# A change to a kernel

A Trainium2 kernel in raw Bass for eight cores. Each change is traced through the code before it is run; then its result is given, and at the end why.

## The inputs

From the reference program:

~~~python
kernel_name = 'mk_cond_seq_d4_seqx_r4_36b2bd'
~~~

The reference program's inputs, by name, type and shape, before any split over the cores:

~~~text
x: float32 [64, 64, 256]
cond_256: float32 [64, 64]
L0_cond_norm_w: float32 [256, 64]
L0_cond_up_w: float32 [2048, 256]
L0_cond_down_w: float32 [256, 1024]
L1_cond_attn_gamma_w: float32 [256, 64]
L1_cond_attn_beta_w: float32 [256, 64]
L1_cond_W_q: float32 [256, 256]
L1_cond_W_k: float32 [256, 256]
L1_cond_W_v: float32 [256, 256]
L1_cond_W_o: float32 [256, 256]
L1_cond_attn_alpha_w: float32 [256, 64]
L1_cond_ffn_gamma_w: float32 [256, 64]
L1_cond_ffn_beta_w: float32 [256, 64]
L1_cond_gate_w: float32 [1024, 256]
L1_cond_hidden_w: float32 [1024, 256]
L1_cond_out_w: float32 [256, 1024]
L1_cond_out_b: float32 [256]
L1_cond_ffn_alpha_w: float32 [256, 64]
L2_cond_weight: float32 [256]
L2_cond_bias: float32 [256]
L2_cond_lin_w: float32 [256, 64]
L2_cond_lin_b: float32 [256]
L3_cond_Wd: float32 [128, 256]
L3_cond_bd: float32 [128]
L3_cond_Wu: float32 [256, 128]
L3_cond_bu: float32 [256]
L3_cond_Wdd: float32 [32768, 64]
L3_cond_bdd: float32 [32768]
L3_cond_Wdu: float32 [32768, 64]
L3_cond_bdu: float32 [32768]
~~~

## The kernel

This version passes the check below. Parts that the changes do not touch are left out, as marked.

~~~python
from contextlib import ExitStack
import numpy as np
import concourse.bass as bass
from concourse import mybir
F32 = mybir.dt.float32
F32R = mybir.dt.float32r
BF16 = mybir.dt.bfloat16
I32 = mybir.dt.int32
ALU = mybir.AluOpType
ACT = mybir.ActivationFunctionType
P = 128
CORES = 8
BATCH, L, D = 64, 64, 256
# ... lines 14 to 17 left out
NB = BATCH // CORES
TOK = NB * L
DC = D // P
FC = FF // P
TILES = TOK // P
BLOCKS = 2
BT = TOK // BLOCKS
BS = NB // BLOCKS
QUARTERS = 4
QW = FF // QUARTERS
# ... lines 28 to 31 left out
PAIRS = NB // 2
MAGIC = 1.5 * 2.0 ** 23
SCORE_SCALE = (HEAD / D) ** 0.5
N_FA, N_BIAS, N_AA = range(3)
NAT = 3 * NB
# ... lines 37 to 39 left out
WARM_UP = (15, 3)
UP_01, UP_23, DOWN = range(3)
HYPER_PIECE = [3 + k for k in range(CHUNKS)]
def wait(eng, sem, value):
    if value > 0:
        eng.wait_ge(sem, value)
def three_pass(tensor, out, stationary, moving, start, stop):
    (s_hi, s_lo), (m_hi, m_lo) = stationary, moving
# ... lines 48 to 54 stand in the diff
    adapter = nc.dram_tensor("adapter_weights", (2 * NB, HYPER), F32, kind="Internal").ap()
    nat_dram = nc.dram_tensor("natural_rows", (NAT, D), F32, kind="Internal").ap()
    out_tiles = out.rearrange("(i p) d -> p i d", p=P)
    with ExitStack() as whole:
        def sem(name):
            return whole.enter_context(nc.semaphore(name))
        def sbuf(name, shape, dtype=F32, stack=whole):
            return stack.enter_context(nc.sbuf_tensor(name, shape, dtype))
        def bank(name):
            return whole.enter_context(nc.psum_tensor(name, [P, 512], F32))
        def shared(pad, *alternatives):
# ... lines 66 to 69 left out
            def room(shape, dtype):
                return -(-int(np.prod(shape[1:])) * (2 if dtype == BF16 else 4) // 32) * 32
            sbuf(pad, [P, max(sum(room(*t[1:]) for t in tensors) for tensors in alternatives) // 4])
            return made
        X = sbuf("X", [P, TILES, D])
        xn = sbuf("xn", [P, TILES, D])
# ... lines 76 to 82 left out
        CT = sbuf("CT", [P, 8, DC, NB])
# ... lines 84 to 86 left out
        sumsq = sbuf("sumsq", [P, TILES])
        rstd = sbuf("rstd", [P, TILES])
        mean_sq = sbuf("mean_sq", [P, TILES])
        minus_half = sbuf("minus_half", [P, 3])
        stats = sbuf("stats", [P, TILES, 6])
        moments = sbuf("moments", [P, TILES, 2])
# ... lines 93 to 99 left out
        v_bd = sbuf("v_bd", [P, NB, 2, HEAD, 8])
# ... lines 101 to 103 left out
        (ring,), (wd, wu) = shared(
            "ring_pad", [("ring", [P, SLOTS, PIECE], F32)], [("wd", [P, NB, D], F32), ("wu", [P, NB, D], F32)])
        (wa_hi, wa_lo), (km1, q1, o0, o1, hy_more, nat, nat_a), (base_in,) = shared(
            "up_pad",
            [(n, [P, QUARTERS, DC, 2 * QW], F32R) for n in ("wa_hi", "wa_lo")],
            [("km1", [P, 2, DC * BS, L], F32), ("q1", [P, DC * BS, 2, L], F32)]
            + [(n, [P, DC, BT], F32) for n in ("o0", "o1")] + [("hy_more", [P, 2, 2, 512], F32), ("nat", [P, TILES, 2, D], F32), ("nat_a", [P, TILES, D], F32)],
            [("base_in", [P, 4, D], F32)])
        (ones, ident_bf, absmax, q_step, q_inv, y_scale, part_max, abs_sum, w_scale, w_rec,
          gelu, quant, q_t, wd_q, _, condw_in, _, prod_01, a_hi, a_lo), (_, wc_raw), (wc_hi, wc_lo) = shared(
            "ffn_pad",
            [("ones", [P, P], F32), ("ident_bf", [P, P], BF16),
             *((n, [P, 8], F32) for n in ("absmax", "q_step", "q_inv", "y_scale")),
             ("part_max", [P, TILES, QUARTERS], F32), *((n, [P, 8], F32) for n in ("abs_sum", "w_scale", "w_rec")),
             ("gelu", [P, 3, QW], F32), ("quant", [P, 2, FF], BF16), ("q_t", [P, 2, FC, P], BF16), ("wd_q", [P, FC, D], BF16),
             ("after_weights", [P, 4 * D + 1016], F32),
             ("condw_in", [C, 7 * D], F32), ("after_condw", [P, D], F32), ("prod_01", [P, 2, FF], F32),
             ("a_hi", [P, TILES, DC, P], F32R), ("a_lo", [P, TILES, DC, P], F32R)],
            [("no_raw", [P, 3, PIECE], F32), ("wc_raw", [P, 3, PIECE], F32)],
            [("wc_hi", [P, 3, PIECE], F32R), ("wc_lo", [P, 3, PIECE], F32R)])
        (first, x_t1), (km0, prod_23), (act_hi, act_lo) = shared(
            "km_pad", [("first", [P, NB + P + DC * P], F32), ("x_t1", [P, DC, P], F32)],
            [("km0", [P, 2, DC * BS, L], F32), ("prod_23", [P, 2, FF], F32)],
            [(n, [P, FC, BT], F32R) for n in ("act_hi", "act_lo")])
        (q0, prob, prob_t), (silu, act_f, x_t, x_b, result, down) = shared(
# ... lines 129 to 133 left out
            + [("result", [P, TILES, D], F32), ("down", [P, 2, BT], F32)])
        km, q_half, attended = [km0, km1], [q0, q1], [o0, o1]
        prod = [prod_01[:, 0], prod_01[:, 1], prod_23[:, 0], prod_23[:, 1]]
        x_t_in = [first[:, NB + P:].rearrange("p (c t) -> p c t", c=DC), x_t1[:, :, :],
# ... lines 138 to 150 left out
        a_u = [bank_u0, bank_u1, bank_o]
# ... lines 152 to 159 left out
        ct_ps = bank_s[:, :].rearrange("p (w c j b) -> p w j c b", w=2, c=DC, j=4)[:, :, :, :, 0:NB]
        ct0_ps = [bank_p[:, 0:NB], bank_t[:, 0:NB]]
# ... lines 162 to 164 left out
        condw_ld, small_ld, base_ld, wb_ld = (
            sem(n) for n in ("condw_ld", "small_ld", "base_ld", "wb_ld"))
        x_ld = [sem(f"x_ld{g}") for g in range(BLOCKS)]
        first_ld, xt1_ld, xt_ld, up0_ld = sem("first_ld"), sem("xt1_ld"), sem("xt_ld"), sem("up0_ld")
        up_ld = [sem(f"up_ld{q}") for q in range(QUARTERS)]
        ffn_ld = [sem(f"ffn_ld{i}") for i in range(3)]
        ring_ld = [sem(f"ring_ld{s}") for s in range(SLOTS)]
        warm_zero, ident_made, ones_made, bd_ones_made, v_zero = (
# ... lines 173 to 179 stand in the diff
        sq_first, sq_made, sq_last = (sem(n) for n in ("sq_first", "sq_made", "sq_last"))
        half_made, mean_sq_made, rstd_made = sem("half_made"), sem("mean_sq_made"), sem("rstd_made")
        a_h_made, a_hi_made, a_lo_dve, a_lo_pool = (
# ... lines 183 to 189 stand in the diff
        n_xn_made, n_turned, n_hg_made, n_h_made, n_hi_made, n_lo_made = (
            sem("n_" + n) for n in ("xn_made", "turned", "hg_made", "h_made", "hi_made", "lo_made"))
        k_done, q_done, v_done, km_made, q_made, v_made = (
            sem("b_" + n) for n in ("k_done", "q_done", "v_done", "km_made", "q_made", "v_made"))
        score_done, max_done, shift_done, exp_done, p_turned, pt_made, pv_done = (
            sem("b_" + n) for n in ("score_done", "max_done", "shift_done", "exp_done", "p_turned", "pt_made", "pv_done"))
        recip_done, on_made, proj_done = sem("b_recip_done"), sem("b_on_made"), sem("b_proj_done")
        b_yt_made, b_resid_done = sem("b_yt_made"), sem("b_resid_done")
        c_up_done, silu_done, c_prod_done, act_hi_made, act_lo_made, c_y_done = (
            sem("c_" + n) for n in ("up_done", "silu_done", "prod_done", "act_hi_made", "act_lo_made", "y_done"))
        act_lo_last = sem("c_act_lo_last")
        lin_made = sem("nat_lin_made")
        cols_made, nat_turned, nat_rows_made, nat_st, nat_ld = (
            sem("nat_" + n) for n in ("cols_made", "turned", "rows_made", "st", "ld"))
        nat_a_ld, base_made = sem("nat_a_ld"), sem("base_made")
        c_bias_made, c_scaled, c_resid_done = sem("c_bias_made"), sem("c_scaled"), sem("c_resid_done")
        wd_ld, wu_ld = ([sem(f"{w}_ld{g}") for g in range(BLOCKS)] for w in ("wd", "wu"))
        c_used = sem("c_used")
        wd_made, wu_made, stats_done = sem("wd_made"), sem("wu_made"), sem("stats_done")
        d_xn_made, d_turned, d_xt_made, d_xb_made, d_down_done, d_relu_done, d_out_done, d_res_made, stored = (
            sem("d_" + n) for n in ("xn_made", "turned", "xt_made", "xb_made", "down_done", "relu_done", "out_done", "res_made",
# ... lines 211 to 215 left out
        def up_index(t, q):
            return 2 * QUARTERS * (t // 2) + 2 * q + t % 2
        def up_half(tensor, q, c):
            return tensor[:, q, c]
        def up_in(q, c):
            return slot_of(q // 2)[:, (q % 2) * 1024 + c * 512:(q % 2) * 1024 + (c + 1) * 512]
# ... lines 222 to 227 left out
        with nc.Block() as block:
            @block.sync
            def _(sp):
                def load(piece, source):
                    sp.dma_start(slot_of(piece), source).then_inc(ring_ld[piece % SLOTS], 16)
                def store_chunks(i):
                    sp.wait_ge(hy_made, 2 * i + 2)
                    for j in range(4):
                        rows = adapter[:, 2 * i * PIECE:(2 * i + 2) * PIECE].rearrange("r (k j n) -> r k j n", k=2, j=4)
                        sp.dma_start(rows[:, :, j], hy_rooms[i % HY_ROOMS][32 * j:32 * j + 2 * NB]).then_inc(hy_st[i % HY_ROOMS], 16)
                def load_hyper(k):
                    piece = HYPER_PIECE[k]
                    before = piece - SLOTS
# ... lines 241 to 247 stand in the diff
                        sp.wait_ge(wdq_made, 1)
                    else:
                        sp.wait_ge(hy_done, HYPER_PIECE.index(before) + 1)
                    load(piece, w_hyper[k])
                def load_ffn(i):
                    if i == 0:
                        sp.wait_ge(ct_rows_done, 1)
                    elif i == 1:
                        sp.wait_ge(quant_done, 2)
                    else:
                        sp.wait_ge(a_up_done, QUARTERS * TILES)
                    sp.dma_start(wc_raw[:, i], w_ffn[i]).then_inc(ffn_ld[i], 16)
                def load_x(g):
                    sp.dma_start(X[:, 2 * g:2 * g + 2], x[g]).then_inc(x_ld[g], 16)
                def load_up(q):
                    sp.dma_start(slot_of(q // 2)[:, (q % 2) * 1024:(q % 2 + 1) * 1024], w_up[q]).then_inc(up_ld[q], 16)
                sp.dma_start(first[:, :], first_in).then_inc(first_ld, 16)
                sp.dma_start(x_t1[:, :, :], x_turned_1).then_inc(xt1_ld, 16)
                load_x(0)
                for q in range(1, QUARTERS):
                    load_up(q)
                sp.dma_start(small[:, :], consts).then_inc(small_ld, 16)
                sp.dma_start(hb[1][:, :, :], x_turned).then_inc(xt_ld, 16)
                load_x(1)
                sp.dma_start(condw_in[:, :], cond_w).then_inc(condw_ld, 16)
# ... lines 273 to 275 left out
                sp.dma_start(wb[:, :, :, :].rearrange("p a c d -> p (a c d)"), w_attn).then_inc(wb_ld, 16)
# ... lines 277 to 287 left out
                for i in range(2, 6):
                    load_hyper(2 * i + 4)
                    if i == 3:
                        sp.wait_ge(nat_st, 16)
                        for s in range(2):
                            rows = nat_dram[(4 + s) * TILES:(5 + s) * TILES].rearrange("r d -> (r d)")
                            sp.dma_start(nat_a[s * L:(s + 1) * L].rearrange("p t d -> p (t d)"),
                                         rows.unsqueeze(0).to_broadcast([L, TILES * D])).then_inc(nat_a_ld, 16)
                    load_hyper(2 * i + 5)
                    store_chunks(i)
                sp.wait_ge(score_done, NB)
                sp.dma_start(base_in[:, :, :], w_base).then_inc(base_ld, 16)
                for s in range(2):
                    rows = nat_dram[s * 2 * TILES:(s + 1) * 2 * TILES].rearrange("r d -> (r d)")
                    sp.dma_start(nat[s * L:(s + 1) * L].rearrange("p t k d -> p (t k d)"),
                                 rows.unsqueeze(0).to_broadcast([L, TILES * 2 * D])).then_inc(nat_ld, 16)
                store_chunks(6)
                store_chunks(7)
                for i in range(HY_ROOMS):
                    sp.wait_ge(hy_st[i], 4 * 16 * (PAIRS_OF_CHUNKS // HY_ROOMS))
                for g in range(BLOCKS):
                    for part, (w, ld) in enumerate(((wd, wd_ld), (wu, wu_ld))):
                        rows = adapter[part * NB + g * BS:part * NB + (g + 1) * BS].rearrange("b (p f) -> p b f", p=P)
                        sp.dma_start(w[:, g * BS:(g + 1) * BS], rows).then_inc(ld[g], 16)
                for i in range(TILES):
                    sp.wait_ge(d_res_made, i + 1)
                    sp.dma_start(out_tiles[:, i], result[:, i]).then_inc(stored, 16)
                sp.wait_ge(stored, 16 * TILES)
            @block.gpsimd
            def _(pool):
# ... lines 318 to 323 left out
                pool.memset(minus_magic, -MAGIC).then_inc(half_made, 1)
# ... lines 325 to 343 left out
                def rsqrt_c(g):
                    pool.wait_ge(sq_made, TILES + g + 1)
# ... lines 346 to 358 left out
                def split_up(q):
                    for c in range(DC):
                        pool.wait_ge(up_hi_made, DC * q + c + 1)
                        pool.tensor_tensor(wa_lo[:, q, c], up_in(q, c), wa_hi[:, q, c].bitcast(F32), ALU.subtract).then_inc(up_lo_pool, 1)
                def split_a(t):
                    pool.wait_ge(a_hi_made, t + 1)
                    pool.tensor_tensor(a_lo[:, t], a_h[t % 2], a_hi[:, t].bitcast(F32), ALU.subtract).then_inc(a_lo_pool, 1)
                def natural_columns():
                    def columns(kind, c):
                        if kind == N_AA:
                            return nat_cols[:, c, 2 * NB:].rearrange("p (s t) -> p t s", s=2)
                        return nat_cols[:, c, 0:2 * NB].rearrange("p (s t k) -> p k t s", s=2, t=TILES)[:, kind]
# ... lines 371 to 375 left out
                        pool.tensor_scalar(CT[:, C_LIN, c], CT[:, C_LIN, c], l2_b[:, c:c + 1], l2_w[:, c:c + 1],
                                           ALU.add, ALU.mult).then_inc(lin_made, 1)
                    pool.tensor_tensor(l2_w2[:, :], l2_w, l2_w, ALU.mult).then_inc(lin_made, 1)
                    for c in range(DC):
                        pool.wait_ge(lin_made, DC + c + 1)
                        pool.tensor_scalar(CT[:, C_LIN, c], CT[:, C_LIN, c], l2_b[:, c:c + 1], None, ALU.add).then_inc(lin_made, 1)
                    for c in range(DC):
# ... lines 383 to 388 stand in the diff
                split_up(3)
                split_a(2)
                rsqrt_a(1)
                split_a(3)
                pool.memset(v_bd[:, :, :, :, :].rearrange("p a b c d -> p (a b c d)"), 0.0).then_inc(v_zero, 1)
                natural_columns()
                rsqrt_b(0)
                rsqrt_b(1)
                pool.wait_ge(n_h_made, BLOCKS)
                for i in range(3):
                    for half in range(2):
                        cols = slice(half * 1024, (half + 1) * 1024)
                        pool.wait_ge(ffn_hi_made, 2 * i + half + 1)
                        pool.tensor_tensor(wc_lo[:, i, cols], wc_raw[:, i, cols], wc_hi[:, i, cols].bitcast(F32),
                                           ALU.subtract).then_inc(ffn_lo_made, 1)
                rsqrt_c(0)
                def act_low(M):
                    m = M % FC
                    pool.wait_ge(act_hi_made, M + 1)
                    pool.tensor_tensor(act_lo[:, m], act_f[:, m % 2], act_hi[:, m].bitcast(F32), ALU.subtract).then_inc(act_lo_made, 1)
# ... lines 409 to 425 left out
            def _(act):
                act.dma_start(up_in(0, 0), w_up[0][:, 0:512]).then_inc(up0_ld, 16)
                act.dma_start(up_in(0, 1), w_up[0][:, 512:1024]).then_inc(up_ld[0], 16)
# ... lines 429 to 432 left out
                def up_high(q, c):
# ... lines 434 to 437 left out
                    act.activation(wa_hi[:, q, c], up_in(q, c), ACT.Identity).then_inc(up_hi_made, 1)
                def a_high(t):
                    act.wait_ge(a_h_made, DC * (t + 1))
                    act.activation(a_hi[:, t], a_h[t % 2], ACT.Identity).then_inc(a_hi_made, 1)
                def gelu_of(t, q):
                    n = up_index(t, q)
                    act.wait_ge(a_up_done, n + 1)
# ... lines 445 to 447 left out
                    act.activation(gelu[:, n % 3], a_u[n % 3][:, QW:2 * QW], ACT.Gelu, scale=rstd[:, t:t + 1]).then_inc(gelu_done, 1)
# ... lines 449 to 454 left out
                def quants(t):
                    act.wait_ge(round_done, t + 1)
                    wait(act, q_turned, t - 1)
                    if t == 0:
                        act.wait_ge(half_made, 2)
                    act.activation(quant[:, t % 2], prod[t], ACT.Identity, bias=minus_magic).then_inc(quant_done, 1)
                def quants_out(t):
                    act.wait_ge(q_turned, t + 1)
                    wait(act, a_down_done, t - 1)
                    act.activation(q_t[:, t % 2], turned_q.rearrange("p (b c) -> p b c", c=P), ACT.Identity).then_inc(qt_made, 1)
                def hyper_out(k):
                    act.wait_ge(hy_done, k + 1)
                    wait(act, hy_st[k // 2 % HY_ROOMS], 4 * 16 * (k // (2 * HY_ROOMS)))
                    act.activation(hy_rooms[k // 2 % HY_ROOMS][:, k % 2], bank_h[:, :], ACT.Copy, scale=0.1).then_inc(hy_made, 1)
                def ffn_high(i, half):
                    if i == half == 0:
                        act.wait_ge(a_resid_done, TILES)
                    act.wait_ge(ffn_ld[i], 16)
                    cols = slice(half * 1024, (half + 1) * 1024)
                    act.activation(wc_hi[:, i, cols], wc_raw[:, i, cols], ACT.Identity).then_inc(ffn_hi_made, 1)
                def norm_high(g):
                    act.wait_ge(n_h_made, BLOCKS + g + 1)
# ... lines 477 to 484 stand in the diff
                up_high(1, 0)
                up_high(1, 1)
                gelu_of(0, 0)
                gelu_of(1, 0)
                up_high(2, 0)
                up_high(2, 1)
                gelu_of(0, 1)
# ... lines 492 to 494 left out
                a_high(2)
                gelu_of(0, 2)
                a_high(3)
# ... lines 498 to 508 left out
                quants(0)
# ... lines 510 to 515 left out
                quants(1)
                quants_out(0)
                hyper_out(0)
# ... lines 519 to 527 left out
                hyper_out(1)
                gelu_of(3, 3)
                quants(2)
                hyper_out(2)
# ... lines 532 to 552 left out
                    act.activation(prob[:, b % 2], prob[:, b % 2], ACT.Exp).then_inc(exp_done, 1)
                def turned_out(b):
                    act.wait_ge(p_turned, b + 1)
                    wait(act, pv_done, b - 1)
                    act.activation(prob_t[:, b % 2], bank_p[:, :], ACT.Identity).then_inc(pt_made, 1)
                def squares_b(g):
                    act.wait_ge(b_resid_done, g + 1)
# ... lines 560 to 566 stand in the diff
                squares(2, sq_made)
                for b in range(NB):
                    if b == 3:
                        keys_out(1)
                    if b == 7:
                        squares_b(0)
                    if b >= 1:
                        turned_out(b - 1)
                    exponent(b)
                    if b == 0:
                        values_out(0)
                        act.wait_ge(a_resid_done, 4)
                        squares(3, sq_made)
# ... lines 580 to 586 stand in the diff
                        act.wait_ge(nat_rows_made, 1)
                        act.dma_start(nat_dram, nat_rows[0:NAT, :]).then_inc(nat_st, 16)
                    if b < 6:
                        ffn_high(*divmod(b, 2))
# ... lines 591 to 597 stand in the diff
                    wait(act, c_prod_done, M - 1)
                    act.activation(silu[:, m % 2], c_u[m % 2][:, 0:BT], ACT.Silu).then_inc(silu_done, 1)
                def act_high(g, m):
                    M = g * FC + m
                    act.wait_ge(c_prod_done, M + 1)
                    if M == BLOCKS * FC - 1:
                        act.wait_ge(c_y_done, DC)
                    else:
# ... lines 606 to 612 left out
                for g in range(BLOCKS):
                    for m in range(FC):
                        silu_of(g, m)
                        act_high(g, m)
                        if g == 0 and m in HYPER_AT_C:
                            hyper_out(HYPER_AT_C[m])
# ... lines 619 to 626 left out
                        act.wait_ge(d_xt_made, DC * T + c + 1)
                        act.activation(x_b[:, g, c, tok], x_t[:, g, c, tok], ACT.Identity, bias=b_up[:, c:c + 1]).then_inc(d_xb_made, 1)
                def results_out(T):
                    g, i = divmod(T, 2)
                    act.wait_ge(d_out_done, T + 1)
                    act.activation(result[:, T], d_out[g][i][:, 0:D], ACT.Copy).then_inc(d_res_made, 1)
                bias_up(0)
                bias_up(1)
# ... lines 635 to 643 stand in the diff
                results_out(3)
            @block.vector
            def _(dve):
                steps = [0]
                def step(ins):
                    steps[0] += 1
                    ins.then_inc(step_done, 1)
                    dve.wait_ge(step_done, steps[0])
                def split_up(q, c):
                    dve.wait_ge(up_hi_made, DC * q + c + 1)
                    dve.tensor_tensor(wa_lo[:, q, c], up_in(q, c), wa_hi[:, q, c].bitcast(F32), ALU.subtract).then_inc(up_lo_dve, 1)
                def a_scale(t):
                    if t == 0:
                        dve.wait_ge(first_ld, 16)
                        dve.wait_ge(ct0_done, 1)
                    elif t == 1:
                        dve.wait_ge(xt1_ld, 16)
                    elif t == 2:
                        dve.wait_ge(xt_ld, 16)
                    if t >= 2:
                        dve.wait_ge(a_hi_made, t - 1)
                        if t == 2:
                            dve.wait_ge(a_lo_dve, 1)
                        else:
                            dve.wait_ge(a_lo_pool, 1)
                    for c in range(DC):
                        dve.scalar_tensor_tensor(out=a_h[t % 2][:, c].rearrange("p (b l) -> p b l", l=L),
                                                 in0=ct0_ps[c][:, 2 * t:2 * t + 2].unsqueeze(2).to_broadcast([P, 2, L]), scalar=1.0,
                                                 in1=x_t_in[t][:, c].rearrange("p (b l) -> p b l", l=L),
                                                 op0=ALU.add, op1=ALU.mult).then_inc(a_h_made, 1)
                def gate(t, q):
                    n = up_index(t, q)
                    dve.wait_ge(gelu_done, n + 1)
                    dve.scalar_tensor_tensor(out=prod[t][:, q * QW:(q + 1) * QW], in0=a_u[n % 3][:, 0:QW], scalar=rstd[:, t:t + 1],
                                             in1=gelu[:, n % 3], op0=ALU.mult, op1=ALU.mult).then_inc(prod_done, 1)
                def largest(t, q):
                    n = up_index(t, q)
                    dve.wait_ge(prod_done, n + 1)
                    dve.tensor_reduce(part_max[:, t, q:q + 1], prod[t][:, q * QW:(q + 1) * QW], mybir.AxisListType.X, ALU.max,
                                      apply_absolute_value=True).then_inc(part_done, 1)
                def scale_back(t):
                    one = slice(t, t + 1)
                    dve.tensor_tensor(y_scale[:, one], q_step[:, one], w_scale[:, 0:1], ALU.mult).then_inc(y_scale_made, 1)
                def quantise(t):
                    one = slice(t, t + 1)
                    dve.wait_ge(part_done, up_index(t, QUARTERS - 1) + 1)
# ... lines 690 to 697 left out
                    dve.tensor_scalar(prod[t], prod[t], q_inv[:, one], MAGIC, ALU.mult, ALU.add).then_inc(round_done, 1)
                def a_residual(t):
                    dve.wait_ge(a_down_done, t + 1)
                    dve.wait_ge(y_scale_made, t + 1)
# ... lines 702 to 715 left out
                    dve.tensor_tensor(h4, bank_t[:, :].rearrange("p (c b l) -> p c b l", c=DC, l=L),
                                      CT[:, gamma, :, seqs].unsqueeze(3).to_broadcast([P, DC, BS, L]), ALU.mult).then_inc(n_hg_made, 1)
                    dve.wait_ge(n_hg_made, n + 1)
                    dve.tensor_tensor(h4, h4, CT[:, beta, :, seqs].unsqueeze(3).to_broadcast([P, DC, BS, L]),
                                      ALU.add).then_inc(n_h_made, 1)
                def condition_low(g):
                    dve.wait_ge(n_hi_made, g + 1)
# ... lines 723 to 732 stand in the diff
                def quantise_weights(i):
                    down_in, wd_flat = slot_of(DOWN), wd_q[:, :, :].rearrange("p a b -> p (a b)")
                    if i == 0:
                        dve.wait_ge(w_rec_made, 1)
                        step(dve.tensor_scalar(down_in, down_in, w_rec[:, 0:1], MAGIC, ALU.mult, ALU.add))
                    elif i == 1:
                        step(dve.tensor_scalar(wd_flat, down_in, MAGIC, 1.0, ALU.subtract, ALU.min))
                    else:
                        dve.tensor_scalar(wd_flat, wd_flat, -1.0, None, ALU.max).then_inc(wdq_made, 1)
                for q in range(QUARTERS):
# ... lines 743 to 745 left out
                    if q == 1:
                        a_scale(2)
                        a_scale(3)
# ... lines 749 to 773 left out
                largest(3, 2)
                a_residual(1)
                gate(2, 3)
                largest(2, 3)
                normalise("B", 0)
                quantise(2)
                condition("B", 0)
# ... lines 781 to 786 stand in the diff
                    dve.wait_ge(score_done, b + 1)
                    dve.tensor_reduce(row_max, scores, mybir.AxisListType.X, ALU.max).then_inc(max_done, 1)
                    dve.wait_ge(max_done, b + 1)
                    wait(dve, p_turned, b - 1)
                    dve.tensor_tensor(prob[:, b % 2].rearrange("p (r a l) -> p r a l", r=2, l=L), scores,
                                      row_max.unsqueeze(3).to_broadcast([P, 2, 4, L]), ALU.subtract).then_inc(shift_done, 1)
                def attend(p):
# ... lines 794 to 817 left out
                for b in range(NB):
# ... lines 819 to 835 left out
                def activate(g, m):
                    M = g * FC + m
# ... lines 838 to 863 left out
                def layer_norm(T):
                    dve.wait_ge(rstd_made, rstd_index_d(T))
                    dve.tensor_scalar(xn[:, T], X[:, T], moments[:, T, 0:1], rstd[:, T:T + 1], ALU.subtract,
                                      ALU.mult).then_inc(d_xn_made, 1)
                def d_condition(T):
                    g, i = divmod(T, 2)
                    dve.wait_ge(d_turned, max(T + 1, 2))
                    if T == 0:
                        dve.wait_ge(lin_made, 2 * DC + 1)
                    for c in range(DC):
                        dve.scalar_tensor_tensor(
                            out=x_t[:, g, c, i * P:(i + 1) * P].rearrange("p (b l) -> p b l", l=L),
                            in0=d_turn_bank[T][:, c * BT + i * P:c * BT + (i + 1) * P].rearrange("p (b l) -> p b l", l=L), scalar=l2_w2[:, c:c + 1],
                            in1=CT[:, C_LIN, c, 2 * T:2 * T + 2].unsqueeze(2).to_broadcast([P, 2, L]),
                            op0=ALU.mult, op1=ALU.add).then_inc(d_xt_made, 1)
# ... lines 879 to 897 left out
                for m in range(FC):
# ... lines 899 to 905 left out
                    if m == 4:
                        layer_norm(0)
                        layer_norm(1)
# ... lines 909 to 913 left out
                    if m == 6:
                        d_condition(0)
                        d_condition(1)
                last = BLOCKS * FC - 1
                dve.wait_ge(act_hi_made, last + 1)
                dve.tensor_tensor(act_lo[:, last % FC], act_f[:, last % 2], act_hi[:, last % FC].bitcast(F32), ALU.subtract).then_inc(act_lo_last, 1)
                whole_weights(1, 1, 0)
                c_residual(2)
                layer_stats(2)
# ... lines 923 to 932 stand in the diff
                    for _ in range(WARM_UP[part]):
                        pe.matmul(bank_h[:, :], quant[:, 0, 0:P], quant[:, 0, 0:512], start=True, stop=True)
                def conditions():
                    pe.wait_ge(condw_ld, 16)
                    pe.wait_ge(small_ld, 16)
                    pe.matmul(bank_s[0:32, 0:D], cond2[0:C, :], condw_in[:, 0:D], start=True, stop=True)
                    pe.matmul(bank_s[0:32, D:2 * D], cond2[0:C, :], condw_in[:, 0:D], start=True, stop=True)
# ... lines 940 to 947 left out
                    ins.then_inc(ct_done, 1)
                def up(t, q):
                    n = up_index(t, q)
                    if q == 0:
                        pe.wait_ge(a_hi_made, t + 1)
                        if t > 0:
                            pe.wait_ge(a_lo_pool, t)
# ... lines 955 to 982 stand in the diff
                    ins.then_inc(q_turned, 1)
                def a_down(t):
                    pe.wait_ge(qt_made, t + 1)
                    if t == 0:
                        pe.wait_ge(wdq_made, 1)
                        pe.wait_ge(step_done, CT_STEPS)
                    wait(pe, a_resid_done, t)
# ... lines 990 to 992 left out
                def hyper(k):
                    pe.wait_ge(*loaded(HYPER_PIECE[k]))
                    wait(pe, hy_made, k)
                    for j in range(4):
                        ins = pe.matmul(bank_h[32 * j:32 * (j + 1), :], cond2[:, :], slot_of(HYPER_PIECE[k])[:, j * 512:(j + 1) * 512],
                                        start=True, stop=True)
                    ins.then_inc(hy_done, 1)
# ... lines 1000 to 1025 left out
                def queries(g):
                    if g == 0:
                        pe.wait_ge(prod_done, QUARTERS * (TILES - 1) + 2)
# ... lines 1029 to 1039 left out
                def score(b):
# ... lines 1041 to 1044 left out
                    if b == 0:
                        pe.wait_ge(prod_done, QUARTERS * TILES)
# ... lines 1047 to 1054 left out
                def turn_probs(b):
                    pe.wait_ge(exp_done, b + 1)
                    wait(pe, pt_made, b)
                    if b == 0:
                        pe.wait_ge(qt_made, TILES)
# ... lines 1060 to 1098 left out
                def natural_turn():
                    pe.wait_ge(cols_made, 3 * DC)
                    pe.wait_ge(a_resid_done, TILES)
# ... lines 1102 to 1108 left out
                def c_up(g, m):
                    M = g * FC + m
# ... lines 1111 to 1114 left out
                    if M == 0:
                        pe.wait_ge(ffn_lo_made, 4)
                        pe.wait_ge(shift_done, NB)
                    if M == 1:
                        pe.wait_ge(pt_made, NB)
# ... lines 1120 to 1126 left out
                def c_down(M, i):
                    g, f = divmod(M, FC)
                    tok = slice(i * P, (i + 1) * P)
                    w_hi, w_lo = (w[:, 2].rearrange("p (f d) -> p f d", d=D) for w in (wc_hi, wc_lo))
                    if M < BLOCKS * FC - 1:
                        pe.wait_ge(act_lo_made, M + 1)
                    else:
                        pe.wait_ge(act_lo_last, 1)
                    if M == 0:
                        pe.wait_ge(ffn_lo_made, 6)
                        if i == 1:
                            pe.wait_ge(on_made, PAIRS - 1)
                    elif f == 0:
                        pe.wait_ge(c_scaled, i + 1)
                    ins = three_pass(pe, c_y[i][:, 0:D], (act_hi[:, f, tok], act_lo[:, f, tok]), (w_hi[:, f], w_lo[:, f]),
                                     f == 0, f == FC - 1)
                    if f == FC - 1:
                        ins = ins.then_inc(c_y_done, 1)
                    return ins
                def c_out(M):
                    for i in range(2):
                        ins = c_down(M, i)
                    if M % FC < FC - 1:
                        ins.then_inc(c_used, 1)
                def d_turn(T):
                    i = T % 2
                    pe.wait_ge(d_xn_made, T + 1)
                    for c in range(DC):
                        ins = pe.transpose(d_turn_bank[T][:, c * BT + i * P:c * BT + (i + 1) * P], xn[:, T, c * P:(c + 1) * P], ident[:, :])
                    ins.then_inc(d_turned, 1)
# ... lines 1157 to 1184 left out
                def d_up(T):
                    g, i = divmod(T, 2)
                    pe.wait_ge(d_relu_done, T + 1)
                    pe.wait_ge(wu_made, T + 1)
                    for s in range(2):
                        rows, tok = slice(s * L, (s + 1) * L), slice((2 * i + s) * L, (2 * i + s + 1) * L)
                        ins = pe.matmul(d_out[g][i][rows, 0:D], down[:, g, tok], wu[:, 2 * T + s], start=False, stop=True)
                    ins.then_inc(d_out_done, 1)
                pe.wait_ge(warm_zero, 1)
                warm_up(0)
                pe.wait_ge(first_ld, 16)
                for c in range(DC):
                    rows = slice(c * C, (c + 1) * C)
# ... lines 1198 to 1209 stand in the diff
                conditions_turn()
                up(3, 0)
                up(2, 1)
                pe.wait_ge(ones_made, 1)
                pe.wait_ge(abs_made, 2)
                pe.matmul(bank_g[:, 0:1], ones[:, :], abs_sum[:, 0:1], start=True, stop=False)
                pe.matmul(bank_g[:, 0:1], ones[:, :], abs_sum[:, 1:2], start=False, stop=True).then_inc(abs_summed, 1)
                hyper(0)
                quants_turn(0)
                up(3, 1)
                quants_turn(1)
                up(2, 2)
                a_down(0)
                up(3, 2)
                a_down(1)
                up(2, 3)
                hyper(1)
                up(3, 3)
                b_turn(0)
                hyper(2)
                quants_turn(2)
                keys(0)
                hyper(3)
# ... lines 1233 to 1235 left out
                for b in range(NB):
# ... lines 1237 to 1241 left out
                        turn_probs(b - 1)
                    if b == 2:
                        b_turn(1)
                    if b >= 2:
                        attend(b - 2)
                    if b == 3:
                        queries(1)
# ... lines 1249 to 1255 stand in the diff
                        natural_turn()
# ... lines 1257 to 1263 stand in the diff
                    if M in HYPER_AT_C:
                        hyper(HYPER_AT_C[M])
                    if 3 <= M < FC or FC + 3 <= M < FC + 4:
                        c_out(M - 3)
                    if M >= FC + 4:
                        c_down(M - 3, 0)
                    if M == 3:
                        b_out(1)
                    if M == 6:
                        c_turn(1)
                    if M == FC - 1:
                        c_out(M - 2)
                    if M == FC:
                        c_out(FC - 2)
                        c_out(FC - 1)
                    if M == FC + 6:
# ... lines 1280 to 1289 stand in the diff
                d_down(0)
# ... lines 1291 to 1301 stand in the diff
                d_straight(3)
                d_up(3)
def kernel(**inputs):
    import concourse.bacc as bacc
    from concourse.bass_utils import run_bass_kernel_spmd
    def chunked(w_t):
        return w_t.reshape(-1, P, w_t.shape[1]).transpose(1, 0, 2)
# ... lines 1309 to 1319 left out
    w_up = i["L0_cond_up_w"].T.reshape(DC, P, 2, QUARTERS, QW).transpose(3, 1, 0, 2, 4).reshape(QUARTERS, P, DC * 2 * QW)
# ... lines 1321 to 1335 left out
    for core in range(CORES):
        seqs = slice(core * NB, (core + 1) * NB)
# ... lines 1338 to 1340 left out
        for part in range(2):
            small[part * C:(part + 1) * C, part * NB:(part + 1) * NB] = cond_t
        small[:, 32:43], small[:, 43:47] = vectors, masks
        turned = tokens.reshape(BLOCKS, BT, DC, P).transpose(0, 3, 2, 1)
        first = np.zeros((P, NB + P + DC * P), np.float32)
        for c in range(DC):
            first[c * C:(c + 1) * C, 0:NB], first[c * C:(c + 1) * C, NB:NB + P] = cond_t, norm_w[c * P:(c + 1) * P].T
        first[:, NB + P:] = turned[0, :, :, 0:P].reshape(P, DC * P)
# ... lines 1349 to 1357 left out
    return np.concatenate([result.results[core]["out"].reshape(NB, L, D) for core in range(CORES)])
~~~

## The check

Each version is built for the chip and then run in the instruction-level simulator with its race detector on. The run must end, and the outputs must be finite and agree with the reference within bounds. A version can fail by a data race, a semaphore race, a deadlock, NaN or inf, wrong values, a read of memory that it has not written, or a refusal by the build. The simulator fills memory that was never written with NaN and refuses most reads of bytes that still belong to an earlier tile.

## Change 1, to the kernel above

~~~diff
--- before.py
+++ after.py
@@ -48,7 +48,7 @@
     tensor.matmul(out, s_hi, m_hi, start=start, stop=False)
     tensor.matmul(out, s_hi, m_lo, start=False, stop=False)
     return tensor.matmul(out, s_lo, m_hi, start=False, stop=stop)
-HYPER_AT_B, HYPER_AT_C = {b: 4 + b for b in range(NB)}, {1: 13, 3: 14, 5: 15}
+HYPER_AT_B, HYPER_AT_C = {b: 3 + b for b in range(1, NB)}, {0: 12, 1: 13, 3: 14, 5: 15}
 HY_ROOMS = 4
 QUERY, KEY, VALUE = range(3)
 def build(nc, x, x_turned, x_turned_1, first_in, consts, cond_w, w_up, w_down, w_attn, w_ffn, w_hyper, w_base, out):
@@ -173,7 +173,7 @@
             sem(n) for n in ("warm_zero", "ident_made", "ones_made", "bd_ones_made", "v_zero"))
         ct0_done, ct_rows_done, ct_rows_made, ct_done, tanh_made, step_done = (
             sem(n) for n in ("ct0_done", "ct_rows_done", "ct_rows_made", "ct_done", "tanh_made", "step_done"))
-        up_hi_made, up_lo_dve, up_lo_pool = sem("up_hi_made"), sem("up_lo_dve"), sem("up_lo_pool")
+        up_hi_made, up_lo_first, up_lo_dve, up_lo_pool = sem("up_hi_made"), sem("up_lo_first"), sem("up_lo_dve"), sem("up_lo_pool")
         abs_made, abs_summed, w_rec_made, wdq_made = (
             sem("abs_made"), sem("abs_summed"), sem("w_rec_made"), sem("wdq_made"))
         ffn_hi_made, ffn_lo_made = sem("ffn_hi_made"), sem("ffn_lo_made")
@@ -183,7 +183,7 @@
             sem(n) for n in ("a_h_made", "a_hi_made", "a_lo_dve", "a_lo_pool"))
         a_up_done, gelu_done, prod_done, part_done, absmax_done, small_done, round_done, quant_done = (
             sem("a_" + n) for n in ("up_done", "gelu_done", "prod_done", "part_done", "absmax_done", "small_done", "round_done", "quant_done"))
-        y_scale_made = sem("a_y_scale_made")
+        y_scale_made, quant_last = sem("a_y_scale_made"), sem("a_quant_last")
         q_turned, qt_made, a_down_done, a_resid_done = sem("q_turned"), sem("qt_made"), sem("a_down_done"), sem("a_resid_done")
         hy_done, hy_made = sem("hy_done"), sem("hy_made")
         hy_st = [sem(f"hy_st{i}") for i in range(HY_ROOMS)]
@@ -241,7 +241,8 @@
                     if before < 0:
                         pass
                     elif before == UP_01:
-                        sp.wait_ge(up_lo_dve, 2 * DC)
+                        sp.wait_ge(up_lo_first, 1)
+                        sp.wait_ge(up_lo_dve, 2 * DC - 1)
                     elif before == UP_23:
                         sp.wait_ge(up_lo_pool, 2 * DC)
                     elif before == DOWN:
@@ -383,6 +384,8 @@
                         pool.tensor_copy(columns(N_FA, c), by_tile(C_FA, c)).then_inc(cols_made, 1)
                         pool.tensor_copy(columns(N_AA, c), by_tile(C_AA, c)).then_inc(cols_made, 1)
                         pool.tensor_scalar(columns(N_BIAS, c), by_tile(C_FA, c), out_b[:, c:c + 1], None, ALU.mult).then_inc(cols_made, 1)
+                pool.wait_ge(up_hi_made, 1)
+                pool.tensor_tensor(wa_lo[:, 0, 0], up_in(0, 0), wa_hi[:, 0, 0].bitcast(F32), ALU.subtract).then_inc(up_lo_first, 1)
                 split_a(1)
                 rsqrt_a(0)
                 split_up(2)
@@ -477,8 +480,8 @@
                     act.activation(h_hi[g][:, :, :], h[:, :, :], ACT.Identity).then_inc(n_hi_made, 1)
                 up_high(0, 0)
                 a_high(0)
+                a_high(1)
                 up_high(0, 1)
-                a_high(1)
                 act.wait_ge(x_ld[0], 16)
                 squares(0, sq_first)
                 squares(1, sq_first)
@@ -560,7 +563,6 @@
                     squares(2 * g, sq_made)
                 keys_out(0)
                 hyper_out(3)
-                quants(3)
                 queries_out(0)
                 quants_out(3)
                 act.wait_ge(a_resid_done, 3)
@@ -580,7 +582,8 @@
                     if b == 3:
                         queries_out(1)
                         values_out(1)
-                    hyper_out(HYPER_AT_B[b])
+                    if b > 0:
+                        hyper_out(HYPER_AT_B[b])
                     if b == 1:
                         act.wait_ge(nat_turned, 1)
                         act.activation(nat_rows[0:NAT, :], bank_t[0:NAT, 0:D], ACT.Identity).then_inc(nat_rows_made, 1)
@@ -591,7 +594,7 @@
                 turned_out(7)
                 norm_high(0)
                 act.activation(warm[:, 0:1], ones_bd[:, 0:1], ACT.Silu)
-                hyper_out(12)
+                hyper_out(11)
                 def silu_of(g, m):
                     M = g * FC + m
                     act.wait_ge(c_up_done, M + 1)
@@ -635,9 +638,9 @@
                 relu(0)
                 relu(1)
                 results_out(0)
-                results_out(1)
                 bias_up(2)
                 relu(2)
+                results_out(1)
                 bias_up(3)
                 relu(3)
                 results_out(2)
@@ -723,10 +726,9 @@
                     dve.tensor_tensor(h_lo[g][:, :, :], h[:, :, :], h_hi[g][:, :, :].bitcast(F32), ALU.subtract).then_inc(n_lo_made, 1)
                 dve.memset(quant[:, 0, 0:512], 0.0).then_inc(warm_zero, 1)
                 a_scale(0)
-                split_up(0, 0)
+                a_scale(1)
                 dve.wait_ge(a_hi_made, 1)
                 dve.tensor_tensor(a_lo[:, 0], a_h[0], a_hi[:, 0].bitcast(F32), ALU.subtract).then_inc(a_lo_dve, 1)
-                a_scale(1)
                 split_up(0, 1)
                 split_up(1, 0)
                 split_up(1, 1)
@@ -781,6 +783,9 @@
                 gate(3, 3)
                 largest(3, 3)
                 quantise(3)
+                dve.wait_ge(round_done, TILES)
+                dve.wait_ge(q_turned, 2)
+                dve.tensor_scalar(quant[:, 1], prod[3], MAGIC, None, ALU.subtract).then_inc(quant_last, 1)
                 def shift(b):
                     scores = s_ps.rearrange("p r (a l) -> p r a l", l=L)
                     row_max = s_max[:, b % 2].rearrange("p (r a) -> p r a", r=2)
@@ -923,10 +928,10 @@
                 c_residual(3)
                 layer_stats(3)
                 layer_norm(2)
+                d_condition(2)
+                layer_norm(3)
+                d_condition(3)
                 whole_weights(1, 1, 1)
-                layer_norm(3)
-                d_condition(2)
-                d_condition(3)
             @block.tensor
             def _(pe):
                 def warm_up(part):
@@ -955,28 +960,33 @@
                     wait(pe, prod_done, n - 2)
                     for c in range(DC):
                         if t == 0 and q < 2:
-                            pe.wait_ge(up_lo_dve, DC * q + c + 1)
+                            pe.wait_ge(up_lo_dve, DC * q + c)
                         if t == 0 and q >= 2:
                             pe.wait_ge(up_lo_pool, DC * (q - 2) + c + 1)
                         ins = three_pass(pe, a_u[n % 3][:, :], (a_hi[:, t, c], a_lo[:, t, c]),
                                          (wa_hi[:, q, c], wa_lo[:, q, c]), c == 0, c == DC - 1)
                     ins.then_inc(a_up_done, 1)
-                def first_up():
+                def first_ups():
                     hi, lo = ([w[:, 0, c] for c in range(DC)] for w in (wa_hi, wa_lo))
-                    pe.wait_ge(a_hi_made, 1)
                     pe.wait_ge(up_hi_made, 1)
-                    pe.matmul(a_u[0][:, :], a_hi[:, 0, 0], hi[0], start=True, stop=False)
-                    pe.wait_ge(up_lo_dve, 1)
-                    pe.matmul(a_u[0][:, :], a_hi[:, 0, 0], lo[0], start=False, stop=False)
+                    for t in range(2):
+                        pe.wait_ge(a_hi_made, t + 1)
+                        pe.matmul(a_u[t][:, :], a_hi[:, t, 0], hi[0], start=True, stop=False)
+                        pe.wait_ge(up_lo_first, 1)
+                        pe.matmul(a_u[t][:, :], a_hi[:, t, 0], lo[0], start=False, stop=False)
+                        pe.wait_ge((a_lo_dve, a_lo_pool)[t], 1)
+                        pe.matmul(a_u[t][:, :], a_lo[:, t, 0], hi[0], start=False, stop=False)
                     pe.wait_ge(up_hi_made, 2)
-                    pe.matmul(a_u[0][:, :], a_hi[:, 0, 1], hi[1], start=False, stop=False)
-                    pe.wait_ge(a_lo_dve, 1)
-                    for c in range(DC):
-                        pe.matmul(a_u[0][:, :], a_lo[:, 0, c], hi[c], start=False, stop=False)
-                    pe.wait_ge(up_lo_dve, DC)
-                    pe.matmul(a_u[0][:, :], a_hi[:, 0, 1], lo[1], start=False, stop=True).then_inc(a_up_done, 1)
+                    for t in range(2):
+                        pe.matmul(a_u[t][:, :], a_hi[:, t, 1], hi[1], start=False, stop=False)
+                        pe.matmul(a_u[t][:, :], a_lo[:, t, 1], hi[1], start=False, stop=False)
+                        pe.wait_ge(up_lo_dve, 1)
+                        pe.matmul(a_u[t][:, :], a_hi[:, t, 1], lo[1], start=False, stop=True).then_inc(a_up_done, 1)
                 def quants_turn(t):
-                    pe.wait_ge(quant_done, t + 1)
+                    if t < TILES - 1:
+                        pe.wait_ge(quant_done, t + 1)
+                    else:
+                        pe.wait_ge(quant_last, 1)
                     wait(pe, qt_made, t)
                     for f in range(FC):
                         ins = pe.transpose(turned_q[:, f * P:(f + 1) * P], quant[:, t % 2, f * P:(f + 1) * P], ident_bf[:, :])
@@ -1198,12 +1208,10 @@
                     ins = pe.matmul(ct0_ps[c], first[rows, NB:NB + P], first[rows, 0:NB], start=True, stop=True)
                 ins.then_inc(ct0_done, 1)
                 warm_up(1)
-                for q in range(QUARTERS):
+                first_ups()
+                for q in range(1, QUARTERS):
                     for t in range(2):
-                        if (t, q) == (0, 0):
-                            first_up()
-                        else:
-                            up(t, q)
+                        up(t, q)
                 conditions()
                 up(2, 0)
                 pe.wait_ge(ident_made, 3)
@@ -1249,7 +1257,8 @@
                         values(1)
                     if b == 6:
                         b_out(0)
-                    hyper(HYPER_AT_B[b])
+                    if b > 0:
+                        hyper(HYPER_AT_B[b])
                     if b == 2:
                         keys(1)
                     if b == 1:
@@ -1257,7 +1266,7 @@
                 c_turn(0)
                 turn_probs(7)
                 attend(6)
-                hyper(12)
+                hyper(11)
                 attend(7)
                 for M in range(BLOCKS * FC):
                     c_up(*divmod(M, FC))
@@ -1280,10 +1289,10 @@
                         d_turn(0)
                         d_turn(1)
                 last = BLOCKS * FC - 1
-                for M in (last - 2, last - 1):
-                    c_down(M, 0)
+                c_down(last - 2, 0)
                 for M in (last - 6, last - 5, last - 4):
                     c_down(M, 1)
+                c_down(last - 1, 0)
                 c_down(last, 0)
                 for M in range(last - 3, last + 1):
                     c_down(M, 1)
@@ -1291,11 +1300,11 @@
                 d_down(1)
                 d_straight(0)
                 d_up(0)
+                d_turn(2)
                 d_straight(1)
-                d_up(1)
-                d_turn(2)
                 d_turn(3)
                 d_down(2)
+                d_up(1)
                 d_down(3)
                 d_straight(2)
                 d_up(2)
~~~

### Trace

1. Hunks in order.
 - The hyper maps shift: B covers b=1..7, giving chunks 4..10, and C gains 0:12.
 - New semaphores `up_lo_first` and `quant_last`.
 - The reuse wait for piece UP_01 becomes `up_lo_first` 1 plus `up_lo_dve` 3.
 - Pool writes `wa_lo[:, 0, 0]`.
 - ACT runs `a_high(1)` before `up_high(0, 1)`.
 - ACT drops `quants(3)`, and `hyper_out` is renumbered.
 - ACT's tail puts `results_out(1)` after `relu(2)`.
 - DVE runs `a_scale(1)` early, drops `split_up(0, 0)`, adds the last quantisation into `quant[:, 1]`, and reorders its tail.
 - PE gets `first_ups`, a new wait in `quants_turn(3)`, renumbered hypers, a reordered `c_down` tail and a reordered D tail.

2. Hyper sequence. PE runs hyper 0,1,2,3, then b=1..7 gives 4..10, then 11 where 12 stood, then M=0,1,3,5 gives 12,13,14,15. All sixteen run once, in order. ACT runs 0..3, 4..10, 11, and at g=0 m=0,1,3,5 it runs 12..15. `hyper(12)` waits `hy_made` 12, met by `hyper_out(11)` before ACT's C loop. `hyper(13)` at M=1 now needs `hyper_out(12)`, which follows `act_high(0,0)`. That needs DVE's first product, fed by `c_up(0)`, already issued. No cycle is printed.

3. Store side. `store_chunks(5)` waits `hy_made` 12, met now by `hyper_out(11)` after `norm_high(0)` rather than in b=7. The `nat` and `base_in` loads queue behind it. Could something before `norm_high(0)` need `nat`? In the old order `squares_b(0)` at b=7 preceded `hyper_out(11)` on ACT and waits `b_resid_done` 1, so the first B residual cannot depend on `nat`. What DVE does between that residual and condition C for block 0 is left out; no printed line there waits on `nat_ld`. Room reuse: k=12 uses room 2 and waits 64 on `hy_st[2]`, supplied by `store_chunks(2)`, whose need is `hy_made` 6. Closed apart from the hidden part.

4. Split count. DVE now increments `up_lo_dve` for (0,1), (1,0), (1,1): values 1, 2, 3. `up(0, 1)` waits DC*1+c, that is 2 then 3, which match (1,0) and (1,1). The last wait in `first_ups` is 1, matching (0,1). The slot reload waits 3 and `up_lo_first` 1, so all four subtractions have read the slot. The ACT reads of it precede those through `up_hi_made`. The two engines write disjoint slices of `wa_lo`.

5. Pool's new instruction waits `up_hi_made` 1. ACT's first increment is `up_high(0, 0)`, which had to have `up_in(0, 0)` loaded. It touches SBUF only, with the same operand kinds as `split_up`. The next instruction, `split_a(1)`, reads other buffers, so Pool core skew does not matter.

6. Start-up cycle? ACT: `up_high(0,0)`, `a_high(0)` (`a_h_made` 2), `a_high(1)` (`a_h_made` 4). DVE makes all four before waiting on `a_hi_made`, and `a_scale(1)` needs only `xt1_ld`. The two tiles use `a_h[0]` and `a_h[1]`. `a_scale(2)` still waits `a_lo_dve` 1 and `a_scale(3)` still waits `a_lo_pool` 1. No cycle.

7. `first_ups`. t=0 goes to `a_u[0]` and t=1 to `a_u[1]`, as `up_index(0,0)`=0 and `up_index(1,0)`=1. Each bank gets start=True once, then hi·lo0, lo·hi0, hi·hi1, lo·hi1, hi·lo1: six products, as two `three_pass` calls give. Interleaved groups lie in different banks; by the Trainium skill's PSUM page `first_mm` clears only its own bank's bits. The waits `(a_lo_dve, a_lo_pool)[t]` are 1 and 1: DVE writes tile 0 and Pool writes tile 1. `a_up_done` reaches 1 then 2, as `gelu_of(0,0)` and `gelu_of(1,0)` expect. The remaining loop over q=1..3 completes the quarters.

8. Last quantisation. `prod[3]` holds x·q_inv+MAGIC after `round_done` 4; subtracting MAGIC gives the same integers as ACT with `minus_magic`, and the output is bf16 in SBUF. `quant[:, 1]` was written by `quants(1)` and read by `quants_turn(1)`; `q_turned` 2 covers both. PE reaches `quants_turn(1)` without needing anything after `quantise(3)`.

9. Counts afterwards: `quant_done` ends at 3. Printed waiters are 2 in `load_ffn(1)` and t+1 for t<3, all reachable. `load_ffn(1)` overwrites `prod_01` only: bytes 32768 to 40960 of the pad, starting from 24576 plus 8192. `prod[3]` lies at 8192 to 12288 in `km_pad`, under `act_lo`. Its later writers follow the chain `quant_last`, `q_turned` 4, `qt_made` 4, `a_down_done`, `a_resid_done` 4. `wc_hi` over `quant` also waits `a_resid_done` 4. No missing edge.

10. `c_down` tail. Token half 0: the loop ends at M-3=12, then 13, 14, 15. Half 1: `c_out` reached 8, then 9, 10, 11, then 12..15. Every term occurs once, start and stop stay first and last, and `c_y_done` still rises for half 0 before half 1.

11. D tail, deadlock question. PE: `d_up(0)`, `d_turn(2)` (`d_xn_made` 3), `d_straight(1)`, `d_turn(3)` (4), `d_down(2)`, `d_up(1)`. DVE: `layer_norm(2)`, `d_condition(2)` waiting `d_turned` 3, `layer_norm(3)`, `d_condition(3)`, last weights. `d_turn(2)` precedes every need of `layer_norm(3)`. `d_up(1)` needs `wu_made` 2, before the moved weight; only `d_up(3)` needs 4. ACT's `relu(2)` needs `d_down(2)`, issued before `d_up(1)`, and `results_out(1)` then waits `d_up(1)`, which needs only `relu(1)`. No cycle.

12. D tail, banks. `d_condition(2)` formerly waited only `d_turned` 3 while `d_turn(3)` could run, so tiles 2 and 3 already needed different banks. `d_turn(2)` is now behind `d_relu_done` 1 instead of 2, so it may overlap `relu(1)`; `d_turn(3)` sits between `d_straight(1)` and `d_up(1)`. A shared bank would collide, or clear the bits that `d_up(1)` with start=False needs. The assignments of `d_turn_bank`, `d_out` and the down bank are left out, and no printed line shows sharing.

13. Weighing. Counts, values and orders in the A phase close. The riskiest new accesses are `d_turn(2)` and `d_turn(3)` moved forward, whose banks are hidden; for the printed part the riskiest is the DVE write of `quant[:, 1]`, closed by `dve.wait_ge(q_turned, 2)`. The forecast is a pass, with residual doubt on the tail banks.

Verdict before the run: it passes the check (chance of passing: 77 in 100).

### Result

The version passed the check. It also gave the right result on a Trainium2 chip.

## Why change 1 passed

A near version deadlocked:

~~~text
DeadlockException: Deadlock detected!
simulate(): machine quiescent with 8 timeline(s) still parked — deadlock:
  Core 0: PE is stuck at I-1354 (EventSemaphore, just before kernel.py:989): a_quant_done (Sem159) is 3 and must be >= 4. Everything found on this core that adds to it has run; ACT I-427 (Activation, kernel.py:463) is the last in program order.
  Core 0: SP is stuck at I-97 (DMACopy, kernel.py:232): hy_done (Sem166) is 4 and must be >= 5. PE I-1414 (Matmult, kernel.py:1004) would add 1, but comes 53 instructions after I-1354, where PE is stuck; 11 more instructions would add to it.
[cut]
~~~

From that version to this one:

~~~diff
--- before.py
+++ after.py
@@ -984,5 +984,8 @@
                         pe.matmul(a_u[t][:, :], a_hi[:, t, 1], lo[1], start=False, stop=True).then_inc(a_up_done, 1)
                 def quants_turn(t):
-                    pe.wait_ge(quant_done, t + 1)
+                    if t < TILES - 1:
+                        pe.wait_ge(quant_done, t + 1)
+                    else:
+                        pe.wait_ge(quant_last, 1)
                     wait(pe, qt_made, t)
                     for f in range(FC):
~~~

The riskiest place is the last quantised tile. The change drops `quants(3)` from ACT, so `quant_done` receives only three increments, from tiles 0, 1 and 2. DVE writes tile 3 instead, into `quant[:, 1]`, and signals `quant_last`. PE's `quants_turn(3)` must follow the new signal, and `pe.wait_ge(quant_last, 1)` does that.

The near version kept `pe.wait_ge(quant_done, t + 1)` for every tile. Its message shows PE parked with `a_quant_done` at 3 and needing 4, and says that everything found on the core that adds to it has run. SP was parked as well, with `hy_done` at 4 and needing 5. The PE matmul that would add 1 stands 53 instructions behind the parked wait, so that stop follows from the first. The rule comes from the code and the message: a wait cannot ask for more increments than the program contains.

The DVE write is ordered on its other side too. `dve.wait_ge(round_done, TILES)` puts it after the rounding of `prod[3]`, and `dve.wait_ge(q_turned, 2)` puts it after PE has transposed tile 1 out of the same half of `quant`.

The trace in hindsight. The forecast was right. Step 8 decided the data order around `quant[:, 1]`, and step 9 came closest to the near version's fault: "`quant_done` ends at 3", with its printed waiters asking for no more than t+1 for t<3. Neither step quotes `pe.wait_ge(quant_last, 1)` itself; step 1 names only a new wait in `quants_turn(3)`. Step 3 rested on left-out DVE lines, and step 12 on the unprinted assignments of `d_turn_bank`, `d_out` and the down bank. The result settles both doubts for the simulator, and the chip run gave the right result as well.

To carry over. When the last trip of a produced tile moves to another engine with its own semaphore, recount the old semaphore's total and check that the consumer's wait for that trip names the new one, and that the new writer waits for the slot's previous reader.
